# A change to a kernel

A Trainium2 kernel in raw Bass. Each change is traced through the code before it is run; then its result is given, and at the end why.

## The inputs

From the reference program:

~~~python
kernel_name = 'mk_lm_tower_d1_tok_ids1024_r4_0a50e3'
~~~

The reference program's inputs, by name, type and shape:

~~~text
x: int32 [4, 512]
L0_tok_e: float32 [8000, 256]
L0_attn_Wq: float32 [256, 256]
L0_attn_Wk: float32 [256, 256]
L0_attn_Wv: float32 [256, 256]
L0_ffn_W_r: float32 [256, 256]
L0_ffn_W_k: float32 [256, 256]
L0_ffn_W_v: float32 [256, 256]
L0_ffn_mu_r: float32 [256]
L0_ffn_mu_k: float32 [256]
~~~

## The kernel

This version passes the check below.

~~~python
import concourse.bass as bass
from concourse import mybir
from contextlib import ExitStack
F32 = mybir.dt.float32
BF16 = mybir.dt.bfloat16
I32 = mybir.dt.int32
ALU = mybir.AluOpType
ACT = mybir.ActivationFunctionType
AX = mybir.AxisListType
B, T, C = 4, 512, 256
H, D = 16, 16
P = 128
NT = T // P
NC = C // P
GH = 4
NG = H // GH
NH = H // NC
VW = 32
LEAD = 6
SCALE = 1.0 / float(C) ** 0.5
EPS = 1e-5
Q_SLOTS = (0, 0, 0, 1, 1, 2)
K_SLOTS = (0, 1, 2, 0, 1, 0)
NS = len(Q_SLOTS)
KS = NS * D
NM = 3
WQ, WK, WV, WR, WF, WO = range(6)
TASKS = {
    (0, 0): ("fr", 1, -2), (0, 1): ("oT", 2, -1), (1, 0): ("fv", 0, -2), (1, 1): ("xT", 0, 1), (2, 0): ("fv", 1, -2),
    (2, 1): ("mT", 1, 0), (3, 0): ("xT", 1, 1), (3, 1): ("qk", 0, 1), (4, 0): ("qk", 1, 1), (4, 1): ("oT", 3, -1),
    (5, 1): ("qk", 2, 1), (6, 0): ("qk", 3, 1), (6, 1): ("mT", 2, 0), (8, 0): ("v", 0, 1), (8, 1): ("oT", 0, 0),
    (9, 1): ("v", 1, 1), (10, 1): ("mT", 3, 0), (11, 0): ("yT", 0, -1), (11, 1): ("yT", 1, -1), (12, 1): ("oT", 1, 0),
    (13, 1): ("fk", 0, -1), (14, 0): ("fk", 1, -1), (14, 1): ("mT", 0, 1), (15, 0): ("fr", 0, -1),
}
WEIGHT_TASKS = {(11, 0): ("w", WR, 0), (12, 0): ("w", WF, 0), (13, 0): ("w", WO, 0)}
LATER = {(1, 0): (9, 0), (2, 0): (9, 1)}
PER_BATCH = {"oT": NG, "mT": NG, "xT": NC, "qk": 2 * NC, "v": NT // 2, "yT": NC, "fk": NC, "fr": NT // 2,
             "fv": NT // 2}
def build(nc, ids, e, wq, wk, wv, wr, wf, wo, mu, out):
    ctx = ExitStack()
    with ctx:
        def sb(name, shape, dt=F32):
            return ctx.enter_context(nc.sbuf_tensor(name, shape, dt))
        def pb(name, shape, dt=F32):
            return ctx.enter_context(nc.psum_tensor(name, shape, dt))
        def sem(name):
            return ctx.enter_context(nc.semaphore(name))
        q_stack = sb("q_stack", [P, H, T], BF16)
        k_stack = sb("k_stack", [P, H, T], BF16)
        probs = sb("probs", [P, 2 * GH, NT, T])
        v_aug = sb("v_aug", [P, NT, H, VW])
        v_new = sb("v_new", [P, NT, H, D])
        h_all = sb("h_all", [P, B * NT, C])
        xn = sb("xn", [P, NT, C])
        xnT = sb("xnT", [P, NC, T])
        qk_part = sb("qk_part", [P, 2 * NC, 3, T], BF16)
        rest = sb("rest", [P, 2, T])
        pvT = sb("pvT", [P, T])
        attn = sb("attn", [P, NT, C])
        h2 = sb("h2", [P, 2, NT, C])
        yn = sb("yn", [P, NT, C])
        ynT = sb("ynT", [P, NC, T + 1])
        dT = rest
        xrT = sb("xrT", [P, NC, T])
        xkT = sb("xkT", [P, NC, T])
        kaT = sb("kaT", [P, NC, T])
        tanh = sb("tanh", [P, NT, C])
        y = sb("y", [P, NT, C])
        wT = sb("wT", [P, 6, NC, C])
        w_nat = probs[:, 0:1, :, :].rearrange("p a b t -> p (a b t)")[:, 0:3 * NC * C].rearrange(
            "p (m r c) -> p m r c", m=3, r=NC)
        w_nat_mix = {WR: y[:, 0:NC, :], WF: y[:, NC:NT, :], WO: tanh[:, 0:NC, :]}
        ones = sb("ones", [NM, T], BF16)
        mu_c = sb("mu_c", [P, 2, NC])
        id_i = sb("id_i", [P, B * NT], I32)
        id_c = sb("id_c", [P, B * NT], I32)
        id_f = sb("id_f", [P, B * NT])
        id_g = sb("id_g", [P, B * NT])
        known = sb("known", [P, B * NT])
        ident = sb("ident", [P, P])
        ident_b = sb("ident_b", [P, P], BF16)
        stats = sb("stats", [P, 2, NT, 6])
        mean_var = sb("mean_var", [P, 2, NT, 2])
        rstd = sb("rstd", [P, 2, NT])
        half = sb("half", [P, NT])
        neg_max = sb("neg_max", [P, 2, GH, NT])
        m_rest = sb("m_rest", [P, 2, GH * NT])
        m_part = sb("m_part", [P, NM, GH * NT], BF16)
        mT = sb("mT", [NM * GH * NT, P], BF16)
        rden = sb("rden", [P, NT, GH])
        ps_st = [pb(f"ps_st{i}", [P, 2, T]) for i in range(2)]
        ps_mx = [pb(f"ps_mx{i}", [P, T]) for i in range(2)]
        ps_pv = pb("ps_pv", [P, T])
        ps_bg = pb("ps_bg", [P, T])
        w_loaded, ids_loaded, mu_loaded = sem("w_loaded"), sem("ids_loaded"), sem("mu_loaded")
        w_mix_loaded, ones_ready, ones_filled = sem("w_mix_loaded"), sem("ones_ready"), sem("ones_filled")
        gathered = [sem(f"gathered{i}") for i in range(B)]
        ids_ready, ident_zero, ident_ready = sem("ids_ready"), sem("ident_zero"), sem("ident_ready")
        id_step, consts_ready, masked = sem("id_step"), sem("consts_ready"), sem("masked")
        w_psum, w_ready = sem("w_psum"), sem("w_ready")
        st_ready, exp_done = sem("st_ready"), sem("exp_done")
        mx_ready, mx_reduced = sem("mx_ready"), sem("mx_reduced")
        pv_done, pvT_ready = sem("pv_done"), sem("pvT_ready")
        filled = [sem(f"filled{c}") for c in range(NC)]
        m_filled = [sem(f"m_filled{i}") for i in range(2)]
        m_step, m_split = sem("m_step"), sem("m_split")
        v_copied = sem("v_copied")
        part1_ready, rest_ready, part2_ready, rest2_ready, part3_ready = (
            sem("part1_ready"), sem("rest_ready"), sem("part2_ready"), sem("rest2_ready"), sem("part3_ready"))
        ln_stats = [sem("ln1_stats"), sem("ln2_stats")]
        ln_var = [sem("ln1_var"), sem("ln2_var")]
        ln_veps = [sem("ln1_veps"), sem("ln2_veps")]
        ln_rstd = [sem("ln1_rstd"), sem("ln2_rstd")]
        ln_done = [sem("ln1_done"), sem("ln2_done")]
        rden_ready, h2_ready = sem("rden_ready"), sem("h2_ready")
        d_ready, mixed, squared = sem("d_ready"), sem("mixed"), sem("squared")
        y_ready, out_done = sem("y_ready"), sem("out_done")
        start_done = sem("start_done")
        full = {k: sem(f"{k}_full") for k in PER_BATCH}
        taken = {k: sem(f"{k}_taken") for k in PER_BATCH}
        def wait(eng, s, value):
            if not isinstance(value, int) or value > 0:
                eng.wait_ge(s, value)
        def nth(kind, i, b):
            return PER_BATCH[kind] * b + (i + 1)
        def tasks_of(b):
            tasks = {at: (kind, i, b + who) for at, (kind, i, who) in TASKS.items() if 0 <= b + who < B}
            if b == 0:
                tasks |= WEIGHT_TASKS
            if b >= B:
                tasks = {LATER.get(at, at): t for at, t in tasks.items()}
            return dict(sorted(tasks.items()))
        spare = [ps_bg, *(ps_st[i][:, k, :] for i in range(2) for k in range(2))]
        bank_of, occupant_before, latest = {}, {}, {m + 1: ("w", m, 0) for m in (WQ, WK, WV)}
        for b in range(-1, B + 2):
            for n, task in enumerate(tasks_of(b).values()):
                k = 0 if 0 <= b < B else n % len(spare)
                bank_of[task] = spare[k][:, :]
                occupant_before[task] = latest.get(k)
                latest[k] = task
        block = ctx.enter_context(nc.Block())
        def weight_out(copy, m, bank):
            for c in range(NC):
                src = bank[:, c * C:(c + 1) * C]
                dst = wT[:, m, c, :]
                if m in (WQ, WK):
                    src = src.rearrange("p (c h d) -> p c h d", c=NC, h=NH)
                    dst = dst.rearrange("p (c d h) -> p c h d", c=NC, h=NH)
                last = copy(dst, src)
            return last
        @block.sync
        def _(sp):
            nc.sync.dma_start(id_i[:], ids).then_inc(ids_loaded, 16)
            for m, w in ((WQ, wq), (WK, wk), (WV, wv)):
                nc.sync.dma_start(w_nat[:, m, :, :], w.rearrange("(r p) c -> p r c", p=P)).then_inc(w_loaded, 16)
            for m, w in ((WR, wr), (WF, wf), (WO, wo)):
                nc.sync.dma_start(w_nat_mix[m], w.rearrange("(r p) c -> p r c", p=P)
                                  ).then_inc(w_mix_loaded, 16)
            nc.sync.dma_start(mu_c[:], mu).then_inc(mu_loaded, 16)
            sp.wait_ge(ones_ready, 1)
            nc.sync.dma_start(k_stack[KS:KS + NM, :, :], ones[:, :].unsqueeze(1).broadcast_to([NM, H, T])
                              ).then_inc(ones_filled, 16)
            def fill(c, b):
                wait(sp, part3_ready, 2 * NC * b + 2 * c + 2)
                wait(sp, st_ready, 2 * H * (b - 1) + 2 * NH * (c + 1))
                for s in range(NS):
                    for stack, slots, qk in ((q_stack, Q_SLOTS, 0), (k_stack, K_SLOTS, 1)):
                        nc.sync.dma_start(stack[s * D:(s + 1) * D, c * NH:(c + 1) * NH, :],
                                          qk_part[:, 2 * c + qk, slots[s], :]).then_inc(filled[c], 16)
            def fill_max(g, b):
                wait(sp, taken["mT"], nth("mT", g, b))
                wait(sp, st_ready, 2 * H * b + (8 * g + 8 - 2 * H))
                nc.sync.dma_start(q_stack[KS:KS + NM, g * GH:(g + 1) * GH, :], mT[:, :]).then_inc(m_filled[g % 2], 16)
            def iteration(b):
                nxt, cur, prv, prv2 = (0 <= b + who < B for who in (1, 0, -1, -2))
                for j in range(H):
                    if j == 0 and cur:
                        fill(1, b)
                    if j == 3 and cur:
                        fill_max(1, b)
                    if j == 7:
                        if cur:
                            fill_max(2, b)
                    if j == 8 and nxt:
                        fill(0, b + 1)
                    if j == 11 and cur:
                        fill_max(3, b)
                    if j == (3 if cur else 10) and prv2:
                        for i in range(2):
                            wait(sp, y_ready, 2 * (b - 2) + i + 1)
                            rows = out[:, (b - 2) * NT + 2 * i:(b - 2) * NT + 2 * i + 2, :]
                            nc.sync.dma_start(rows, y[:, 2 * i:2 * i + 2, :]).then_inc(out_done, 16)
                    if j == 15 and nxt:
                        fill_max(0, b + 1)
            for b in range(-1, B + 2):
                iteration(b)
            sp.wait_ge(out_done, 2 * 16 * B)
        @block.gpsimd
        def _(pool):
            nc.gpsimd.memset(ident[:], 0.0).then_inc(ident_zero, 1)
            nc.gpsimd.memset(ident_b[:], 0.0).then_inc(ident_zero, 1)
            pool.wait_ge(ident_zero, 2)
            for m in (ident, ident_b):
                nc.gpsimd.affine_select(out=m[:], in_=m[:], compare_op=ALU.not_equal, fill=1.0, base=0,
                                        pattern=[[-1, P]], channel_multiplier=1).then_inc(ident_ready, 1)
            pool.wait_ge(ids_ready, 1)
            def gather(b):
                for t in range(b * NT, (b + 1) * NT):
                    nc.gpsimd.indirect_dma_start(h_all[:, t, :], None, e,
                                                 bass.IndirectOffsetOnAxis(ap=id_c[:, t:t + 1], axis=0)
                                                 ).then_inc(gathered[b], 16)
            gather(0)
            nc.gpsimd.memset(half[:], -0.5).then_inc(consts_ready, 1)
            nc.gpsimd.memset(ynT[:, :, 0:1], 0.0).then_inc(consts_ready, 1)
            pool.wait_ge(consts_ready, 2)
            def rstd_of(ln, b):
                wait(pool, ln_stats[ln], b + 1)
                nc.gpsimd.tensor_scalar(rstd[:, ln, :], mean_var[:, ln, :, 1], EPS, None, ALU.add
                                        ).then_inc(ln_veps[ln], 1)
                wait(pool, ln_veps[ln], b + 1)
                nc.gpsimd.tensor_tensor(rstd[:, ln, :], rstd[:, ln, :], half[:], ALU.pow).then_inc(ln_rstd[ln], 1)
            def split_max(g, b):
                gi = NG * b + g
                wait(pool, mx_reduced, 16 * b + 16 * b * 3 + (16 * g + 16))
                nm = neg_max[:, g % 2, :, :].rearrange("p h t -> p (h t)")
                wait(pool, full["mT"], gi)
                nc.gpsimd.tensor_copy(m_part[:, 0, :], nm).then_inc(m_step, 1)
                wait(pool, m_step, 4 * gi + 1)
                nc.gpsimd.tensor_tensor(m_rest[:, 0, :], nm, m_part[:, 0, :], ALU.subtract).then_inc(m_step, 1)
                wait(pool, m_step, 4 * gi + 2)
                nc.gpsimd.tensor_copy(m_part[:, 1, :], m_rest[:, 0, :]).then_inc(m_step, 1)
                wait(pool, m_step, 4 * gi + 3)
                nc.gpsimd.tensor_tensor(m_rest[:, 1, :], m_rest[:, 0, :], m_part[:, 1, :], ALU.subtract).then_inc(m_step, 1)
                wait(pool, m_step, 4 * gi + 4)
                nc.gpsimd.tensor_copy(m_part[:, 2, :], m_rest[:, 1, :]).then_inc(m_split, 1)
            def third_part(i, b):
                wait(pool, part2_ready, 2 * NC * b + (i + 1))
                nc.gpsimd.tensor_tensor(qk_part[:, i, 2, :], rest[:, i % 2, :], qk_part[:, i, 1, :], ALU.subtract
                                        ).then_inc(part3_ready, 1)
            def iteration(b):
                nxt, cur, prv, prv2 = (0 <= b + who < B for who in (1, 0, -1, -2))
                for j in range(H):
                    if j == 13 and b + 2 < B:
                        rstd_of(0, b + 2)
                    if j == 1 and nxt and not cur:
                        rstd_of(0, b + 1)
                        if not cur:
                            nc.gpsimd.memset(v_aug[:], 1.0).then_inc(consts_ready, 1)
                            pool.wait_ge(consts_ready, 3)
                            gather(1)
                    if j == 3 and cur and b + 2 < B:
                        gather(b + 2)
                    if j in (2, 6, 10) and cur:
                        split_max((j + 2) // 4, b)
                    if j == 14 and nxt:
                        split_max(0, b + 1)
                    if 1 <= j <= NT and cur:
                        kt = j - 1
                        wait(pool, taken["v"], nth("v", kt // 2, b))
                        wait(pool, pv_done, 4 * NG * b + (kt - 3))
                        nc.gpsimd.tensor_copy(v_aug[:, kt, :, 0:D], v_new[:, kt, :, :]).then_inc(v_copied, 1)
                    if j in (5, 7) and nxt:
                        for i in (j - 5, j - 4):
                            third_part(i, b + 1)
                    if j == 6 and prv and cur:
                        wait(pool, taken["oT"], nth("oT", 3, b - 1))
                        wait(pool, y_ready, 2 * (b - 2))
                        nc.gpsimd.tensor_tensor(h2[:, (b - 1) % 2], h_all[:, (b - 1) * NT:b * NT, :], attn[:], ALU.add
                                                ).then_inc(h2_ready, 1)
                    if j == 9 and prv:
                        rstd_of(1, b - 1)
                    if j == 12 and prv and cur:
                        for c in range(NC):
                            wait(pool, taken["yT"], nth("yT", c, b - 1))
                            wait(pool, mixed, 2 * NC * (b - 1))
                            nc.gpsimd.tensor_tensor(dT[:, c, :], ynT[:, c, 1:T + 1], ynT[:, c, 0:T], ALU.subtract
                                                    ).then_inc(d_ready, 1)
                    if j == 15 and prv and cur:
                        for c in range(NC):
                            wait(pool, taken["fk"], nth("fk", c, b - 1))
                            nc.gpsimd.tensor_tensor(kaT[:, c, :], kaT[:, c, :], kaT[:, c, :], ALU.mult
                                                    ).then_inc(squared, 1)
            for b in range(-1, B + 2):
                iteration(b)
        @block.scalar
        def _(act):
            for m in (WQ, WK, WV):
                act.wait_ge(w_psum, m + 1)
                weight_out(nc.scalar.copy, m, spare[m + 1]).then_inc(w_ready, 1)
            def exponentials(b, j, p):
                n = 2 * (H * b + j) + p
                wait(act, st_ready, n + 1)
                if p == 0 and j % GH == 0:
                    wait(act, pv_done, 4 * NG * b + (j - 4))
                nc.scalar.activation(probs[:, j % (2 * GH), 2 * p:2 * p + 2, :], ps_st[p][:, :, :], ACT.Exp,
                                     scale=SCALE).then_inc(exp_done, 1)
            def second_part(i, b):
                wait(act, rest_ready, 2 * NC * b + (i + 1))
                nc.scalar.copy(qk_part[:, i, 1, :], rest[:, i % 2, :]).then_inc(part2_ready, 1)
            def background(task):
                kind, i, b = task
                if kind in ("oT", "fv"):
                    return
                if kind == "w":
                    act.wait_ge(w_psum, i + 1)
                    weight_out(nc.scalar.copy, i, ps_bg).then_inc(w_ready, 1)
                    return
                bank = bank_of[task]
                wait(act, full[kind], nth(kind, i, b))
                if kind == "xT":
                    wait(act, full["v"], 2 * b)
                    nc.scalar.copy(xnT[:, i, :], bank).then_inc(taken[kind], 1)
                if kind == "qk":
                    wait(act, filled[i // 2], 16 * 2 * NS * b)
                    nc.scalar.copy(qk_part[:, i, 0, :], bank).then_inc(part1_ready, 1)
                if kind == "v":
                    wait(act, v_copied, NT * b)
                    nc.scalar.copy(v_new[:, 2 * i:2 * i + 2, :, :].rearrange("p t h d -> p (t h d)"), bank
                                   ).then_inc(taken[kind], 1)
                if kind == "mT":
                    g = NG * b + i
                    wait(act, m_filled[(i + 1) % 2], 16 * (2 * b + (i + 1) // 2))
                    nc.scalar.copy(mT[:], bank[0:NM * GH * NT, 0:P // 2].bitcast(BF16)).then_inc(taken[kind], 1)
                if kind == "yT":
                    wait(act, mixed, 2 * NC * b)
                    nc.scalar.copy(ynT[:, i, 1:T + 1], bank).then_inc(taken[kind], 1)
                if kind == "fk":
                    wait(act, full["fv"], 2 * b)
                    nc.scalar.activation(kaT[:, i, :], bank, ACT.Relu).then_inc(taken[kind], 1)
                if kind == "fr":
                    wait(act, taken["fv"], 2 * b)
                    nc.scalar.activation(tanh[:, 2 * i:2 * i + 2, :].rearrange("p t c -> p (t c)"), bank,
                                         ACT.Tanh, scale=0.5).then_inc(taken[kind], 1)
            def iteration(b):
                nxt, cur, prv, prv2 = (0 <= b + who < B for who in (1, 0, -1, -2))
                tasks = tasks_of(b)
                for j in range(H):
                    done = j // GH - 2 if j % GH == 0 else None
                    if done is not None and (cur if done >= 0 else prv):
                        wait(act, pv_done, 4 * NG * b + (4 * done + 4))
                        wait(act, full["oT"], NG * b + done)
                        nc.scalar.copy(pvT[:], ps_pv[:]).then_inc(pvT_ready, 1)
                    for p in range(2):
                        if cur:
                            exponentials(b, j, p)
                        if (j, p) in tasks:
                            kind, i, whose = tasks[j, p]
                            background(tasks[j, p])
                            if kind == "qk" and not cur:
                                second_part(i, whose)
                        at = (j, 0) if p else (j - 1, 1)
                        if cur and at in tasks and tasks[at][0] == "qk":
                            second_part(*tasks[at][1:])
            for b in range(-1, B + 2):
                iteration(b)
        @block.vector
        def _(dve):
            vocab = e.shape[0]
            dve.wait_ge(ids_loaded, 16)
            nc.vector.tensor_copy(id_f[:], id_i[:]).then_inc(id_step, 1)
            dve.wait_ge(id_step, 1)
            nc.vector.tensor_scalar(id_g[:], id_f[:], 0.0, float(vocab - 1), ALU.max, ALU.min).then_inc(id_step, 1)
            dve.wait_ge(id_step, 2)
            nc.vector.tensor_copy(id_c[:], id_g[:]).then_inc(ids_ready, 1)
            nc.vector.tensor_tensor(known[:], id_f[:], id_g[:], ALU.is_equal).then_inc(id_step, 1)
            dve.wait_ge(id_step, 3)
            nc.vector.memset(ones[:], 1.0).then_inc(ones_ready, 1)
            def mask(b, t):
                dve.wait_ge(gathered[b], 16 * NT)
                n = b * NT + t
                nc.vector.tensor_scalar(h_all[:, n, :], h_all[:, n, :], known[:, n:n + 1], None, ALU.mult
                                        ).then_inc(masked, 1)
                dve.wait_ge(masked, n + 1)
            def ln_statistics(ln, b, t):
                src = h_all[:, b * NT + t, :] if ln == 0 else h2[:, b % 2, t, :]
                nc.vector.bn_stats(stats[:, ln, t, :], src).then_inc(ln_var[ln], 1)
            def ln_aggregate(ln, b):
                wait(dve, ln_var[ln], NT * (b + 1))
                for t in range(NT):
                    last = nc.vector.bn_aggr(mean_var[:, ln, t, :], stats[:, ln, t, :])
                last.then_inc(ln_stats[ln], 1)
            def ln_apply(ln, b, tiles):
                wait(dve, ln_rstd[ln], b + 1)
                wait(dve, full["xT" if ln == 0 else "yT"], NC * b)
                for t in tiles:
                    src = h_all[:, b * NT + t, :] if ln == 0 else h2[:, b % 2, t, :]
                    nc.vector.tensor_scalar((xn, yn)[ln][:, t, :], src, mean_var[:, ln, t, 0:1],
                                            rstd[:, ln, t:t + 1], ALU.subtract, ALU.mult).then_inc(ln_done[ln], 1)
            def maxima(b, head, g, tiles):
                for t in tiles:
                    n = 4 * H * b + (4 * head + t)
                    wait(dve, mx_ready, n + 1)
                    if head % GH == 0 and t == 0:
                        wait(dve, m_split, NG * b + (g - 1))
                    nc.vector.tensor_reduce(neg_max[:, g % 2, head % GH, t:t + 1], ps_mx[t % 2][:], AX.X, ALU.max,
                                            negate=True).then_inc(mx_reduced, 1)
            def background(task, cur):
                kind, i, b = task
                bank = bank_of[task]
                if kind == "qk":
                    n = 2 * NC * b + i
                    wait(dve, part1_ready, n + 1)
                    wait(dve, part3_ready, n - 1)
                    nc.vector.tensor_tensor(rest[:, i % 2, :], bank, qk_part[:, i, 0, :], ALU.subtract
                                            ).then_inc(rest_ready, 1)
                if kind == "oT":
                    wait(dve, full["oT"], nth("oT", i, b))
                    sums = bank.rearrange("p (t h w) -> p t h w", t=NT, h=GH)
                    wait(dve, taken["oT"], NG * b + i)
                    nc.vector.reciprocal(rden[:], sums[:, :, :, D]).then_inc(rden_ready, 1)
                    wait(dve, rden_ready, NG * b + (i + 1))
                    if i == 0:
                        wait(dve, h2_ready, b)
                    dst = attn[:, :, i * GH * D:(i + 1) * GH * D].rearrange("p t (h d) -> p t h d", h=GH)
                    nc.vector.tensor_tensor(dst, sums[:, :, :, 0:D], rden[:, :, :].unsqueeze(3).broadcast_to([P, NT, GH, D]),
                                            ALU.mult).then_inc(taken["oT"], 1)
                if kind == "fv":
                    wait(dve, full["fv"], nth("fv", i, b))
                    wait(dve, taken["fr"], nth("fr", i, b))
                    wait(dve, out_done, 16 * 2 * b)
                    flat = lambda a: a[:, 2 * i:2 * i + 2, :].rearrange("p t c -> p (t c)")
                    nc.vector.scalar_tensor_tensor(flat(y), flat(tanh), 1.0, bank, ALU.add, ALU.mult
                                                   ).then_inc(taken["fv"], 1)
                    wait(dve, taken["fv"], nth("fv", i, b))
                    nc.vector.scalar_tensor_tensor(flat(y), flat(y), 0.5, flat(h2[:, b % 2]), ALU.mult, ALU.add
                                                   ).then_inc(y_ready, 1)
                if kind == "fk" and not cur:
                    wait(dve, taken["fk"], nth("fk", i, b))
                    nc.vector.tensor_tensor(kaT[:, i, :], kaT[:, i, :], kaT[:, i, :], ALU.mult).then_inc(squared, 1)
            def mix(m, dst, b):
                wait(dve, full["fr"], 2 * b)
                for c in range(NC):
                    wait(dve, d_ready, NC * b + (c + 1))
                    nc.vector.scalar_tensor_tensor(dst[:, c, :], dT[:, c, :], mu_c[:, m, c:c + 1],
                                                   ynT[:, c, 0:T], ALU.mult, ALU.add).then_inc(mixed, 1)
            def iteration(b):
                nxt, cur, prv, prv2 = (0 <= b + who < B for who in (1, 0, -1, -2))
                tasks = tasks_of(b)
                for j in range(H):
                    head, ahead = (j + LEAD) % H, (j + LEAD) // H
                    todo = [0, 1, 2, 3] if (nxt if ahead else cur) else []
                    if b < 0 and j == 0:
                        for t in range(NT):
                            mask(0, t)
                            ln_statistics(0, 0, t)
                        ln_aggregate(0, 0)
                    if j in (9, 11) and b + 2 < B:
                        for t in (j - 9, j - 8):
                            mask(b + 2, t)
                            ln_statistics(0, b + 2, t)
                    if j == 11 and b + 2 < B:
                        ln_aggregate(0, b + 2)
                    if j < 2 and nxt:
                        ln_apply(0, b + 1, (2 * j, 2 * j + 1))
                    if j == 7 and prv:
                        if not cur:
                            wait(dve, taken["oT"], nth("oT", 3, b - 1))
                            wait(dve, y_ready, 2 * (b - 2))
                            nc.vector.tensor_tensor(h2[:, (b - 1) % 2], h_all[:, (b - 1) * NT:b * NT, :], attn[:], ALU.add
                                                    ).then_inc(h2_ready, 1)
                        wait(dve, h2_ready, b)
                    if j in (7, 8) and prv:
                        for t in (2 * (j - 7), 2 * (j - 7) + 1):
                            ln_statistics(1, b - 1, t)
                    if j == 8 and prv:
                        ln_aggregate(1, b - 1)
                    for p in range(2):
                        if todo:
                            maxima(b + ahead, head, head // GH, todo[2 * p:2 * p + 1])
                        if (j, p) in tasks:
                            background(tasks[j, p], cur)
                        if j == 10 and prv:
                            ln_apply(1, b - 1, (2 * p, 2 * p + 1))
                        if todo:
                            maxima(b + ahead, head, head // GH, todo[2 * p + 1:2 * p + 2])
                    if j == 12 and prv:
                        if not cur:
                            for c in range(NC):
                                wait(dve, taken["yT"], nth("yT", c, b - 1))
                                nc.vector.tensor_tensor(dT[:, c, :], ynT[:, c, 1:T + 1], ynT[:, c, 0:T], ALU.subtract
                                                        ).then_inc(d_ready, 1)
                        wait(dve, mu_loaded, 16)
                        mix(1, xkT, b - 1)
                    if j == (13 if cur else 12) and prv:
                        mix(0, xrT, b - 1)
            for b in range(-1, B + 2):
                iteration(b)
        @block.tensor
        def _(pe):
            def transpose_weight(m, src, bank):
                for c in range(NC):
                    for r in range(NC):
                        last = nc.tensor.transpose(bank[:, c * C + r * P:c * C + (r + 1) * P],
                                                   src[:, r, c * P:(c + 1) * P], ident[:])
                last.then_inc(w_psum, 1)
            pe.wait_ge(ident_ready, 2)
            for m in (WQ, WK, WV):
                pe.wait_ge(w_loaded, 3 * 16)
                transpose_weight(m, w_nat[:, m], spare[m + 1])
            def scores_transposed(b, j, p):
                n = 2 * (H * b + j) + p
                if p == 0 and j % GH == 0:
                    g = j // GH
                    wait(pe, m_filled[g % 2], 16 * (2 * b + (g // 2 + 1)))
                wait(pe, exp_done, n - 1)
                for i in range(2):
                    kt = 2 * p + i
                    last = nc.tensor.matmul(ps_st[p][:, i, :], k_stack[0:KS + NM, j, kt * P:(kt + 1) * P],
                                            q_stack[0:KS + NM, j, :], start=True, stop=True)
                last.then_inc(st_ready, 1)
            def scores_for_max(b, head, tiles):
                if head % NH == 0 and tiles[0] == 0:
                    wait(pe, filled[head // NH], 16 * 2 * NS * (b + 1))
                for t in tiles:
                    n = 4 * H * b + (4 * head + t)
                    wait(pe, mx_reduced, n - 1)
                    nc.tensor.matmul(ps_mx[t % 2][:], q_stack[0:KS, head, t * P:(t + 1) * P], k_stack[0:KS, head, :],
                                     start=True, stop=True).then_inc(mx_ready, 1)
            def weighted_sums(b, g, kt):
                gi = NG * b + g
                if kt == 0:
                    wait(pe, exp_done, 8 * gi + 8)
                    wait(pe, pvT_ready, gi)
                wait(pe, v_copied, NT * b + (kt + 1))
                for h in range(GH):
                    last = nc.tensor.matmul(ps_pv[h * VW:(h + 1) * VW, :], v_aug[:, kt, g * GH + h, :],
                                            probs[:, (g % 2) * GH + h, kt, :], start=(kt == 0), stop=(kt == NT - 1),
                                            tile_position=(0, h * VW))
                last.then_inc(pv_done, 1)
            def background(task):
                kind, i, b = task
                bank = bank_of[task]
                mm, last = nc.tensor.matmul, None
                if kind == "w":
                    wait(pe, w_mix_loaded, 3 * 16)
                    transpose_weight(i, w_nat_mix[i], bank)
                    return
                if kind in ("xT", "yT"):
                    ln = 0 if kind == "xT" else 1
                    wait(pe, ln_done[ln], NT * (b + 1))
                    for t in range(NT):
                        last = nc.tensor.transpose(bank[:, t * P:(t + 1) * P], (xn, yn)[ln][:, t, i * P:(i + 1) * P],
                                                   ident[:])
                if kind == "qk":
                    wait(pe, taken["xT"], NC * (b + 1))
                    wait(pe, w_ready, WV + 1)
                    tile, m = i // 2, (WQ, WK)[i % 2]
                    for c in range(NC):
                        last = mm(bank[:], wT[:, m, c, tile * P:(tile + 1) * P], xnT[:, c, :],
                                  start=(c == 0), stop=(c == NC - 1))
                if kind == "v":
                    for t in range(2):
                        for c in range(NC):
                            tok = 2 * i + t
                            last = mm(bank[:, t * C:(t + 1) * C], xnT[:, c, tok * P:(tok + 1) * P], wT[:, WV, c, :],
                                      start=(c == 0), stop=(c == NC - 1))
                if kind == "mT":
                    wait(pe, m_split, NG * b + (i + 1))
                    last = nc.tensor.transpose(bank[0:NM * GH * NT, 0:P // 2].bitcast(BF16),
                                               m_part[:, :, :].rearrange("p a n -> p (a n)"), ident_b[:])
                if kind == "oT":
                    wait(pe, pvT_ready, NG * b + (i + 1))
                    for t in range(NT):
                        last = nc.tensor.transpose(bank[:, t * P:(t + 1) * P], pvT[:, t * P:(t + 1) * P], ident[:])
                if kind == "fk":
                    wait(pe, mixed, 2 * NC * b + NC)
                    wait(pe, w_ready, 6)
                    for c in range(NC):
                        last = mm(bank[:], wT[:, WF, c, i * P:(i + 1) * P], xkT[:, c, :],
                                  start=(c == 0), stop=(c == NC - 1))
                if kind == "fr":
                    wait(pe, mixed, 2 * NC * (b + 1))
                    for t in range(2):
                        for c in range(NC):
                            tok = 2 * i + t
                            last = mm(bank[:, t * C:(t + 1) * C], xrT[:, c, tok * P:(tok + 1) * P], wT[:, WR, c, :],
                                      start=(c == 0), stop=(c == NC - 1))
                if kind == "fv":
                    wait(pe, squared, NC * (b + 1))
                    for t in range(2):
                        for c in range(NC):
                            tok = 2 * i + t
                            last = mm(bank[:, t * C:(t + 1) * C], kaT[:, c, tok * P:(tok + 1) * P], wT[:, WO, c, :],
                                      start=(c == 0), stop=(c == NC - 1))
                last.then_inc(full[kind], 1)
            def out_of_bank(task):
                kind, i, b = task
                if kind == "w":
                    wait(pe, w_ready, i + 1)
                else:
                    wait(pe, rest_ready if kind == "qk" else taken[kind], nth(kind, i, b))
            def iteration(b):
                nxt, cur, prv, prv2 = (0 <= b + who < B for who in (1, 0, -1, -2))
                tasks = tasks_of(b)
                if b == 0:
                    for task in tasks_of(-1).values():
                        out_of_bank(task)
                    pe.wait_ge(ones_filled, 16)
                    pe.wait_ge(consts_ready, 3)
                for j in range(H):
                    head, ahead = (j + LEAD) % H, (j + LEAD) // H
                    def task_at(place):
                        task = tasks.get((j, place))
                        if task is not None:
                            if occupant_before[task] is not None:
                                out_of_bank(occupant_before[task])
                            background(task)
                    def maximum(t):
                        if nxt if ahead else cur:
                            scores_for_max(b + ahead, head, (t,))
                    if cur:
                        scores_transposed(b, j, 0)
                    maximum(0)
                    task_at(0)
                    maximum(1)
                    if cur:
                        scores_transposed(b, j, 1)
                    maximum(2)
                    g = j // GH - 1
                    if cur if g >= 0 else prv:
                        weighted_sums(b + (0 if g >= 0 else -1), g % NG, j % GH)
                    task_at(1)
                    maximum(3)
            for b in range(-1, B + 2):
                iteration(b)
def kernel(x, L0_tok_e, L0_attn_Wq, L0_attn_Wk, L0_attn_Wv, L0_ffn_W_r, L0_ffn_W_k, L0_ffn_W_v, L0_ffn_mu_r,
           L0_ffn_mu_k):
    import numpy as np
    import concourse.bacc as bacc
    from concourse.bass_utils import run_bass_kernel_spmd
    nc = bacc.Bacc("TRN2", target_bir_lowering=False, num_devices=1)
    arrays = {
        "ids": np.ascontiguousarray(np.asarray(x).reshape(B * NT, P).T),
        "e": np.asarray(L0_tok_e),
        "wq": np.asarray(L0_attn_Wq), "wk": np.asarray(L0_attn_Wk), "wv": np.asarray(L0_attn_Wv),
        "wr": np.asarray(L0_ffn_W_r), "wf": np.asarray(L0_ffn_W_k), "wo": np.asarray(L0_ffn_W_v),
        "mu": np.ascontiguousarray(np.stack([np.asarray(L0_ffn_mu_r), np.asarray(L0_ffn_mu_k)])
                                   .reshape(2, NC, P).transpose(2, 0, 1)),
    }
    args = [nc.dram_tensor(n, a.shape, mybir.dt.from_np(a.dtype), kind="ExternalInput").ap()
            for n, a in arrays.items()]
    out = nc.dram_tensor("out", (B * NT * P, C), F32, kind="ExternalOutput").ap()
    build(nc, *args, out.rearrange("(n p) c -> p n c", p=P))
    r = run_bass_kernel_spmd(nc, [arrays], core_ids=[0])
    return np.asarray(r.results[0]["out"]).reshape(B, T, C)
~~~

## The check

Each version is built for the chip and then run in the instruction-level simulator with its race detector on. The run must end, and the outputs must be finite and agree with the reference within bounds. A version can fail by a data race, a semaphore race, a deadlock, NaN or inf, wrong values, a read of memory that it has not written, or a refusal by the build. The simulator fills memory that was never written with NaN and refuses most reads of bytes that still belong to an earlier tile.

## Change 1, to the kernel above

~~~diff
--- before.py
+++ after.py
@@ -26,14 +26,23 @@
 NM = 3
 WQ, WK, WV, WR, WF, WO = range(6)
 TASKS = {
-    (0, 0): ("fr", 1, -2), (0, 1): ("oT", 2, -1), (1, 0): ("fv", 0, -2), (1, 1): ("xT", 0, 1), (2, 0): ("fv", 1, -2),
-    (2, 1): ("mT", 1, 0), (3, 0): ("xT", 1, 1), (3, 1): ("qk", 0, 1), (4, 0): ("qk", 1, 1), (4, 1): ("oT", 3, -1),
-    (5, 1): ("qk", 2, 1), (6, 0): ("qk", 3, 1), (6, 1): ("mT", 2, 0), (8, 0): ("v", 0, 1), (8, 1): ("oT", 0, 0),
-    (9, 1): ("v", 1, 1), (10, 1): ("mT", 3, 0), (11, 0): ("yT", 0, -1), (11, 1): ("yT", 1, -1), (12, 1): ("oT", 1, 0),
-    (13, 1): ("fk", 0, -1), (14, 0): ("fk", 1, -1), (14, 1): ("mT", 0, 1), (15, 0): ("fr", 0, -1),
+    (0, 0): ("fr", 0, -2), (0, 1): ("oT", 2, -1), (1, 0): ("fr", 1, -2), (1, 1): ("xT", 0, 1), (2, 0): ("xT", 1, 1),
+    (2, 1): ("mT", 1, 0), (3, 0): ("qk", 0, 1), (4, 0): ("qk", 1, 1), (4, 1): ("oT", 3, -1), (5, 0): ("fv", 0, -2),
+    (6, 0): ("qk", 2, 1), (6, 1): ("mT", 2, 0), (7, 0): ("qk", 3, 1), (8, 0): ("fv", 1, -2), (8, 1): ("oT", 0, 0),
+    (9, 0): ("v", 0, 1), (10, 1): ("mT", 3, 0), (11, 0): ("v", 1, 1), (12, 0): ("yT", 0, -1), (12, 1): ("yT", 1, -1),
+    (13, 1): ("oT", 1, 0), (14, 0): ("fk", 0, -1), (14, 1): ("mT", 0, 1), (15, 0): ("fk", 1, -1),
 }
-WEIGHT_TASKS = {(11, 0): ("w", WR, 0), (12, 0): ("w", WF, 0), (13, 0): ("w", WO, 0)}
-LATER = {(1, 0): (9, 0), (2, 0): (9, 1)}
+EXTRAS = {
+    (0, 0): ("apply1", 0, 1), (0, 1): ("apply1", 1, 1), (0, 2): ("apply1", 2, 1), (0, 3): ("apply1", 3, 1),
+    (6, 3): ("stats2", 0, -1), (7, 1): ("stats2", 1, -1), (7, 3): ("stats2", 2, -1), (9, 0): ("stats2", 3, -1),
+    (9, 1): ("aggr2", 0, -1), (9, 2): ("stats1", 0, 2), (10, 2): ("stats1", 1, 2),
+    (11, 0): ("apply2", 0, -1), (11, 1): ("apply2", 1, -1), (11, 2): ("apply2", 2, -1), (11, 3): ("apply2", 3, -1),
+    (12, 2): ("stats1", 2, 2), (13, 0): ("stats1", 3, 2), (13, 2): ("aggr1", 0, 2),
+    (13, 1): ("mix_k", 0, -1), (13, 3): ("mix_k", 1, -1), (14, 2): ("mix_r", 0, -1), (15, 0): ("mix_r", 1, -1),
+}
+EXTRAS_AHEAD = {(8, q): ("stats1", q, 2) for q in range(NT)} | {(9, 0): ("aggr1", 0, 2)}
+WEIGHT_TASKS = {(5, 0): ("w", WR, 0), (12, 0): ("w", WF, 0), (15, 0): ("w", WO, 0)}
+LATER = {(5, 0): (9, 0), (8, 0): (9, 1)}
 PER_BATCH = {"oT": NG, "mT": NG, "xT": NC, "qk": 2 * NC, "v": NT // 2, "yT": NC, "fk": NC, "fr": NT // 2,
              "fv": NT // 2}
 def build(nc, ids, e, wq, wk, wv, wr, wf, wo, mu, out):
@@ -113,7 +122,8 @@
         ln_rstd = [sem("ln1_rstd"), sem("ln2_rstd")]
         ln_done = [sem("ln1_done"), sem("ln2_done")]
         rden_ready, h2_ready = sem("rden_ready"), sem("h2_ready")
-        d_ready, mixed, squared = sem("d_ready"), sem("mixed"), sem("squared")
+        d_ready, squared = sem("d_ready"), sem("squared")
+        mixed = [sem("mixed_r"), sem("mixed_k")]
         y_ready, out_done = sem("y_ready"), sem("out_done")
         start_done = sem("start_done")
         full = {k: sem(f"{k}_full") for k in PER_BATCH}
@@ -130,6 +140,12 @@
             if b >= B:
                 tasks = {LATER.get(at, at): t for at, t in tasks.items()}
             return dict(sorted(tasks.items()))
+        def extras_of(b):
+            extras = {at: (kind, i, b + who) for at, (kind, i, who) in EXTRAS.items() if 0 <= b + who < B}
+            if b < 0:
+                extras = {at: x for at, x in extras.items() if x[0] != "stats1" and x[0] != "aggr1"}
+                extras |= {at: (kind, i, b + who) for at, (kind, i, who) in EXTRAS_AHEAD.items()}
+            return extras
         spare = [ps_bg, *(ps_st[i][:, k, :] for i in range(2) for k in range(2))]
         bank_of, occupant_before, latest = {}, {}, {m + 1: ("w", m, 0) for m in (WQ, WK, WV)}
         for b in range(-1, B + 2):
@@ -185,7 +201,7 @@
                         fill(0, b + 1)
                     if j == 11 and cur:
                         fill_max(3, b)
-                    if j == (3 if cur else 10) and prv2:
+                    if j == 10 and prv2:
                         for i in range(2):
                             wait(sp, y_ready, 2 * (b - 2) + i + 1)
                             rows = out[:, (b - 2) * NT + 2 * i:(b - 2) * NT + 2 * i + 2, :]
@@ -240,7 +256,7 @@
             def iteration(b):
                 nxt, cur, prv, prv2 = (0 <= b + who < B for who in (1, 0, -1, -2))
                 for j in range(H):
-                    if j == 13 and b + 2 < B:
+                    if j == (14 if cur else 9) and b + 2 < B:
                         rstd_of(0, b + 2)
                     if j == 1 and nxt and not cur:
                         rstd_of(0, b + 1)
@@ -259,20 +275,21 @@
                         wait(pool, taken["v"], nth("v", kt // 2, b))
                         wait(pool, pv_done, 4 * NG * b + (kt - 3))
                         nc.gpsimd.tensor_copy(v_aug[:, kt, :, 0:D], v_new[:, kt, :, :]).then_inc(v_copied, 1)
-                    if j in (5, 7) and nxt:
-                        for i in (j - 5, j - 4):
+                    if j in (5, 8) and nxt:
+                        for i in (0, 1) if j == 5 else (2, 3):
                             third_part(i, b + 1)
                     if j == 6 and prv and cur:
                         wait(pool, taken["oT"], nth("oT", 3, b - 1))
                         wait(pool, y_ready, 2 * (b - 2))
                         nc.gpsimd.tensor_tensor(h2[:, (b - 1) % 2], h_all[:, (b - 1) * NT:b * NT, :], attn[:], ALU.add
                                                 ).then_inc(h2_ready, 1)
-                    if j == 9 and prv:
+                    if j == 10 and prv:
                         rstd_of(1, b - 1)
                     if j == 12 and prv and cur:
                         for c in range(NC):
                             wait(pool, taken["yT"], nth("yT", c, b - 1))
-                            wait(pool, mixed, 2 * NC * (b - 1))
+                            wait(pool, mixed[0], NC * (b - 1))
+                            wait(pool, mixed[1], NC * (b - 1))
                             nc.gpsimd.tensor_tensor(dT[:, c, :], ynT[:, c, 1:T + 1], ynT[:, c, 0:T], ALU.subtract
                                                     ).then_inc(d_ready, 1)
                     if j == 15 and prv and cur:
@@ -322,7 +339,8 @@
                     wait(act, m_filled[(i + 1) % 2], 16 * (2 * b + (i + 1) // 2))
                     nc.scalar.copy(mT[:], bank[0:NM * GH * NT, 0:P // 2].bitcast(BF16)).then_inc(taken[kind], 1)
                 if kind == "yT":
-                    wait(act, mixed, 2 * NC * b)
+                    wait(act, mixed[0], NC * b)
+                    wait(act, mixed[1], NC * b)
                     nc.scalar.copy(ynT[:, i, 1:T + 1], bank).then_inc(taken[kind], 1)
                 if kind == "fk":
                     wait(act, full["fv"], 2 * b)
@@ -427,62 +445,55 @@
                 if kind == "fk" and not cur:
                     wait(dve, taken["fk"], nth("fk", i, b))
                     nc.vector.tensor_tensor(kaT[:, i, :], kaT[:, i, :], kaT[:, i, :], ALU.mult).then_inc(squared, 1)
-            def mix(m, dst, b):
-                wait(dve, full["fr"], 2 * b)
-                for c in range(NC):
-                    wait(dve, d_ready, NC * b + (c + 1))
-                    nc.vector.scalar_tensor_tensor(dst[:, c, :], dT[:, c, :], mu_c[:, m, c:c + 1],
-                                                   ynT[:, c, 0:T], ALU.mult, ALU.add).then_inc(mixed, 1)
+            def mix(m, dst, c, b):
+                wait(dve, mu_loaded, 16)
+                wait(dve, full["fk"] if m else full["fr"], 2 * b)
+                wait(dve, d_ready, NC * b + (c + 1))
+                nc.vector.scalar_tensor_tensor(dst[:, c, :], dT[:, c, :], mu_c[:, m, c:c + 1],
+                                               ynT[:, c, 0:T], ALU.mult, ALU.add).then_inc(mixed[m], 1)
+            def extra(kind, i, b):
+                if kind == "stats1":
+                    mask(b, i)
+                    ln_statistics(0, b, i)
+                if kind == "stats2":
+                    if i == 0:
+                        wait(dve, h2_ready, b + 1)
+                    ln_statistics(1, b, i)
+                if kind in ("aggr1", "aggr2"):
+                    ln_aggregate(0 if kind == "aggr1" else 1, b)
+                if kind in ("apply1", "apply2"):
+                    ln_apply(0 if kind == "apply1" else 1, b, (i,))
+                if kind == "mix_k":
+                    mix(1, xkT, i, b)
+                if kind == "mix_r":
+                    mix(0, xrT, i, b)
             def iteration(b):
-                nxt, cur, prv, prv2 = (0 <= b + who < B for who in (1, 0, -1, -2))
-                tasks = tasks_of(b)
+                nxt, cur, prv = (0 <= b + who < B for who in (1, 0, -1))
+                tasks, extras = tasks_of(b), extras_of(b)
                 for j in range(H):
                     head, ahead = (j + LEAD) % H, (j + LEAD) // H
-                    todo = [0, 1, 2, 3] if (nxt if ahead else cur) else []
                     if b < 0 and j == 0:
                         for t in range(NT):
                             mask(0, t)
                             ln_statistics(0, 0, t)
                         ln_aggregate(0, 0)
-                    if j in (9, 11) and b + 2 < B:
-                        for t in (j - 9, j - 8):
-                            mask(b + 2, t)
-                            ln_statistics(0, b + 2, t)
-                    if j == 11 and b + 2 < B:
-                        ln_aggregate(0, b + 2)
-                    if j < 2 and nxt:
-                        ln_apply(0, b + 1, (2 * j, 2 * j + 1))
-                    if j == 7 and prv:
-                        if not cur:
-                            wait(dve, taken["oT"], nth("oT", 3, b - 1))
-                            wait(dve, y_ready, 2 * (b - 2))
-                            nc.vector.tensor_tensor(h2[:, (b - 1) % 2], h_all[:, (b - 1) * NT:b * NT, :], attn[:], ALU.add
-                                                    ).then_inc(h2_ready, 1)
-                        wait(dve, h2_ready, b)
-                    if j in (7, 8) and prv:
-                        for t in (2 * (j - 7), 2 * (j - 7) + 1):
-                            ln_statistics(1, b - 1, t)
-                    if j == 8 and prv:
-                        ln_aggregate(1, b - 1)
-                    for p in range(2):
-                        if todo:
-                            maxima(b + ahead, head, head // GH, todo[2 * p:2 * p + 1])
-                        if (j, p) in tasks:
-                            background(tasks[j, p], cur)
-                        if j == 10 and prv:
-                            ln_apply(1, b - 1, (2 * p, 2 * p + 1))
-                        if todo:
-                            maxima(b + ahead, head, head // GH, todo[2 * p + 1:2 * p + 2])
-                    if j == 12 and prv:
-                        if not cur:
-                            for c in range(NC):
-                                wait(dve, taken["yT"], nth("yT", c, b - 1))
-                                nc.vector.tensor_tensor(dT[:, c, :], ynT[:, c, 1:T + 1], ynT[:, c, 0:T], ALU.subtract
-                                                        ).then_inc(d_ready, 1)
-                        wait(dve, mu_loaded, 16)
-                        mix(1, xkT, b - 1)
-                    if j == (13 if cur else 12) and prv:
-                        mix(0, xrT, b - 1)
+                    if j == 6 and prv and not cur:
+                        wait(dve, taken["oT"], nth("oT", 3, b - 1))
+                        wait(dve, y_ready, 2 * (b - 2))
+                        nc.vector.tensor_tensor(h2[:, (b - 1) % 2], h_all[:, (b - 1) * NT:b * NT, :], attn[:], ALU.add
+                                                ).then_inc(h2_ready, 1)
+                    if j == 13 and prv and not cur:
+                        for c in range(NC):
+                            wait(dve, taken["yT"], nth("yT", c, b - 1))
+                            nc.vector.tensor_tensor(dT[:, c, :], ynT[:, c, 1:T + 1], ynT[:, c, 0:T], ALU.subtract
+                                                    ).then_inc(d_ready, 1)
+                    for q in range(NT):
+                        if nxt if ahead else cur:
+                            maxima(b + ahead, head, head // GH, (q,))
+                        if q in (0, 2) and (j, q // 2) in tasks:
+                            background(tasks[j, q // 2], cur)
+                        if (j, q) in extras:
+                            extra(*extras[j, q])
             for b in range(-1, B + 2):
                 iteration(b)
         @block.tensor
@@ -563,13 +574,13 @@
                     for t in range(NT):
                         last = nc.tensor.transpose(bank[:, t * P:(t + 1) * P], pvT[:, t * P:(t + 1) * P], ident[:])
                 if kind == "fk":
-                    wait(pe, mixed, 2 * NC * b + NC)
+                    wait(pe, mixed[1], NC * (b + 1))
                     wait(pe, w_ready, 6)
                     for c in range(NC):
                         last = mm(bank[:], wT[:, WF, c, i * P:(i + 1) * P], xkT[:, c, :],
                                   start=(c == 0), stop=(c == NC - 1))
                 if kind == "fr":
-                    wait(pe, mixed, 2 * NC * (b + 1))
+                    wait(pe, mixed[0], NC * (b + 1))
                     for t in range(2):
                         for c in range(NC):
                             tok = 2 * i + t
~~~

### Trace

1. The hunks in order.
 - Tables: `TASKS` is re-timed. `EXTRAS` and `EXTRAS_AHEAD` place LN and mix work by (j, q); a new `WEIGHT_TASKS`/`LATER` place weight work and the tail's fv by (j, p).
 - Semaphores: `mixed` becomes a pair, [r, k].
 - `extras_of` is new.
 - SP: the output DMA moves to j == 10 always.
 - Pool: `rstd_of(0)` at j 14 (9 before batch 0), `third_part` at 5 and 8, `rstd_of(1)` at 10, `dT` waits on both `mixed`.
 - ACT: the `yT` copy waits on both.
 - DVE: `mix` goes per c, the loop is by q, and the h2 add and `dT` for the tail move to j 6 and 13.
 - PE: `fk` waits `mixed[1]`, `fr` waits `mixed[0]`.

2. Do table keys collide? At b = 0, `tasks |= WEIGHT_TASKS` hits (5,0), (12,0) and (15,0). Their normal entries are fv −2, yT −1 and fk −1, all filtered out at b = 0. At b ≥ 4, LATER moves fv to (9,0) and (9,1); (9,0) is v with who 1, filtered out. `EXTRAS_AHEAD` (9,0) meets stats2 −1 only at b = −1, where that is absent. No task is lost. Weights still run WR, WF, WO, so `w_psum` and `w_ready` 4, 5, 6 are right.

3. Do `y` and `tanh` keep the raw weights until transposed? WO in `tanh` is transposed at b = 0 (15,0). ACT writes `tanh` first at b = 2 (0,0), after its own `act.wait_ge(w_psum, i + 1)` for all three. `y` is first written by fv at b = 2. Closed.

4. LN1 at b = −1: DVE does batch 0 statistics, then apply1 at (0,0) waits `ln_rstd[0]` ≥ 1; pool gives it at j 1. Pool issues `gather(1)` there. Stats for batch 1 run at (8,q), aggr1 at (9,0), then pool j 9 `rstd_of(0, 1)` waits `ln_stats[0]` ≥ 2. Apply1 of batch 1 is at b = 0 (0,q).
 At b = 0, batch 2: stats (9,2), (10,2), (12,2), (13,0), aggr (13,2), pool j 14. `masked` n+1 stays sequential (9..12). `mean_var` is replaced only after apply1 of the previous batch: `ln_aggregate` waits `ln_var`, raised by statistics that DVE issues after that apply, and that apply had waited for pool's rstd. Batch 3 follows at b = 1; none at b = 2.

5. Could pool j 14 stall mT0 in a cycle? `rstd_of(0, b+2)` precedes `split_max(0, b+1)`, and PE (14,1) waits for that split. The aggr1 at (13,2) follows DVE's oT1, which needs PE (13,1). PE (13,1) precedes (14,1). ACT's pvT copy for it is at j 12, with `full["oT"]` ≥ NG*b+1 from (8,1). No cycle. The next pvT copy, at j 0, needs oT1, done at (13,1).

6. The qk chain shares `rest` with `dT`. qk0..3 sit at (3,0), (4,0), (6,0), (7,0). With cur, ACT does `second_part` at p = 1 of the same j, since `at = (j, 0)`. Pool j 5 takes parts 0 and 1; DVE qk2 needs part3 ≥ 4B+1 and qk3 ≥ 4B+2, both met at pool j 5. Pool j 8 takes parts 2 and 3. SP `fill(0)` at j 8 needs only 4B+2; `fill(1)` comes next iteration.
 Can `dT` overwrite a live `rest`? Pool writes it at j 12 after its own third parts, each of which waited `part2_ready`, and behind pool's wait on its own `ln_veps` in `rstd_of(1)` at j 10, which covers those third parts. Can the next qk0 overwrite a `dT` still read? mix_r of c 1 is at (15,0) on DVE; PE waits for it with `mixed[0]` before fr at the next (0,0), ahead of its qk matmuls, and the qk subtract on DVE waits `part1_ready`, which ACT raises after PE's `full["qk"]`. Closed.

7. LN2 for batch b−1: h2 is added on pool j 6 after taken oT 3 from (4,1); stats2 at (6,3) waits `h2_ready` ≥ b; aggr2 (9,1); pool j 10 rstd; apply2 (11,q); yT (12,0), (12,1). Does pool j 6 need anything at or past DVE (6,3)? `split_max(2)` needs heads 8..11, reduced at j 2..5. No. Does pool j 10 wait past DVE (9,1)? `split_max(3)` follows the rstd and needs heads 12..15, j 6..9. No.

8. Mix: pool `dT` at j 12 waits ACT yT 0 and 1. mix_k at (13,1), (13,3) increments `mixed[1]` by 2 per batch; mix_r at (14,2), (15,0) increments `mixed[0]` likewise. PE fk0 at (14,0) waits `mixed[1]` ≥ NC*(b+1), for batch 0 value 2, which both c must give. fr at the next iteration's (0,0) waits `mixed[0]` ≥ 2.
 Is `xkT` overwritten early? `full["fk"]` ≥ 2*b: fk1 of the previous batch, PE (15,0) one iteration before. `xrT`: `full["fr"]` ≥ 2*b, met at (1,0). `ynT` is rewritten only after both `mixed` reach NC*b. This covers pool's read too, because mix waited `d_ready`. Closed; no use of the old scalar `mixed` remains.

9. fv: fr0 (0,0), fr1 (1,0), fv0 (5,0), fv1 (8,0). PE's fv needs `squared` from pool j 15 of the previous iteration, which follows ACT fk1 at (15,0). `tanh` is rewritten after `taken["fv"]` ≥ 2*b. `y` waits `out_done` ≥ 32*b; the prior output left SP at j 10 of the previous iteration. SP's j 10 wait needs `y_ready` from (8,0), or (9,1) in the tail, neither needing SP past j 10. `fill_max(3)` at j 11 still precedes PE's j 12 demand. h2 halves: pool's write for batch b−1 waits `y_ready` ≥ 2(b−2), covering b−3 in that half.

10. Tail banks at b = 4: fr0 ps_bg, oT2 ps_st0 half 0, fr1 half 1, oT3 ps_st1 half 0, fv0 half 1, fv1 ps_bg, then yT0, yT1, fk0, fk1 on spares 1..4. Could oT2 overwrite scores not yet exponentiated? At j 0 `weighted_sums` for gi = 15 comes before `task_at(1)` and waits `exp_done` ≥ 128, which is all of them. fr1 at (1,0) is later. At b = 5 fr0, fr1, fv0, fv1 take ps_bg and spares 1..3, each with its `occupant_before` wait. One bank per half, so no sharing.

11. Tail on DVE, b = 4: h2 at j 6 waits oT 3 and `y_ready` ≥ 4 (batch 1, from b = 3). fv0 at (9,0) needs nothing later. `dT` at j 13 follows yT at (12,x) and precedes mix_k. Squares at (14,0), (15,0) wait `taken["fk"]`; fk1's square needs no mix_r, which comes after it in (15,0). Increment owners of `h2_ready`, `d_ready` and `squared` change from pool to DVE: DVE had waited 3 and 6 on the first two, and ACT's fk waits `full["fv"]` ≥ 6, behind PE's `squared` ≥ 6. Ordered.

12. First trip banks at b = −1: nine tasks in the same order over five spares; b = 0 waits `out_of_bank` for all. One semaphore more makes about 73, under the 256 on the core, of which some are reserved. No new operand kinds appear.

13. Nothing failed. The riskiest access is the `rest`/`dT` reuse with mix_r as late as (15,0); the `d_ready` wait in `mix` and the `part1_ready` wait before the qk subtract close it. The tail's ps_st reuse is closed by `wait(pe, exp_done, 8 * gi + 8)`. The forecast is a pass.

Verdict before the run: it passes the check (chance of passing: 88 in 100).

### Result

The version passed the check.

## Why change 1 passed

A near version deadlocked:

~~~text
DeadlockException: Deadlock detected!
simulate(): machine quiescent with 6 timeline(s) still parked — deadlock:
  Core 0: PE waits for SP, SP waits for DVE, DVE waits for PE.
  Core 0: PE is stuck at I-3332 (EventSemaphore, just before kernel.py:519): m_filled0 (Sem126) is 80 and must be >= 96. SP I-176 (DMACopy, kernel.py:189) would add 16, but comes 2 instructions after I-173, where SP is stuck; 2 more instructions would add to it.
  Core 0: SP is stuck at I-173 (DMACopy, kernel.py:208): y_ready (Sem152) is 1 and must be >= 2. DVE I-1844 (TensorScalarPtr, kernel.py:443) would add 1, but comes 3 instructions after I-1839, where DVE is stuck; 6 more instructions would add to it.
[cut]
~~~

From that version to this one:

~~~diff
--- before.py
+++ after.py
@@ -39,5 +39,5 @@
     (11, 0): ("apply2", 0, -1), (11, 1): ("apply2", 1, -1), (11, 2): ("apply2", 2, -1), (11, 3): ("apply2", 3, -1),
     (12, 2): ("stats1", 2, 2), (13, 0): ("stats1", 3, 2), (13, 2): ("aggr1", 0, 2),
-    (13, 3): ("mix_k", 0, -1), (14, 0): ("mix_k", 1, -1), (14, 2): ("mix_r", 0, -1), (15, 0): ("mix_r", 1, -1),
+    (13, 1): ("mix_k", 0, -1), (13, 3): ("mix_k", 1, -1), (14, 2): ("mix_r", 0, -1), (15, 0): ("mix_r", 1, -1),
 }
 EXTRAS_AHEAD = {(8, q): ("stats1", q, 2) for q in range(NT)} | {(9, 0): ("aggr1", 0, 2)}
@@ -202,5 +202,5 @@
                     if j == 11 and cur:
                         fill_max(3, b)
-                    if j == (3 if cur else 10) and prv2:
+                    if j == 10 and prv2:
                         for i in range(2):
                             wait(sp, y_ready, 2 * (b - 2) + i + 1)
@@ -286,5 +286,5 @@
                     if j == 10 and prv:
                         rstd_of(1, b - 1)
-                    if j == 13 and prv and cur:
+                    if j == 12 and prv and cur:
                         for c in range(NC):
                             wait(pool, taken["yT"], nth("yT", c, b - 1))
~~~

The easiest place to break is the SP queue, because the output DMA now waits for a much later producer. This version issues it under `if j == 10 and prv2`. By then SP has issued `fill_max(2, b)` at j 7 and `fill(0, b + 1)` at j 8. PE can therefore pass its group 2 wait at j 8, run fv1 at (8, 0) and let DVE raise `y_ready`. `fill_max(3, b)` at j 11 is first needed by PE at j 12.

The near version kept `j == (3 if cur else 10)`. At b = 2 SP's second wait is `2 * (b - 2) + i + 1` = 2, and the message shows `y_ready` at 1: fv0 at (5, 0) was done, fv1 was not. SP therefore never reached `fill_max(2, 2)`. PE needs `16 * (2 * b + (g // 2 + 1))` = 96 with b = 2, g = 2, and `m_filled0` is 80. PE waits there before its fv1 task, and DVE's fv1 needs `full["fv"]` from PE, so the cycle closes.

The rule, from the code, is that each engine issues in program order, so a wait blocks everything behind it. The kernel before the change could use j 3 because fv1 stood at (2, 0). The other two hunks move `mix_k` and `dT` and do not touch this cycle.

On a chip. No chip run of this version is shown, and a pass in the simulator leaves that open.

The trace in hindsight. The forecast was right. Step 9 decided it: SP's j 10 wait needs `y_ready` from (8, 0), or (9, 1) in the tail, "neither needing SP past j 10". Step 13 ranked the `rest`/`dT` reuse as riskiest instead; the near run failed at the output DMA.

Step 7 is false where it says "split_max(3) follows the rstd" and answers "No". In pool's code `if j in (2, 6, 10) and cur` stands before `if j == 10 and prv`, so split_max(3) comes first. It needs head 15's last maximum, at DVE (9, 3), which is past (9, 1). This is harmless: apply2 starts at (11, 0).

The pass settles, for the simulator, that no cycle or reported race remains.

To carry over. When a producer task is moved to a later slot, check every DMA whose wait on it sits in an in-order queue: each later transfer behind that wait must not be one that the producer itself needs.
